# A change to a kernel

A Trainium2 kernel in raw Bass. Each change is traced through the code before it is run; then its result is given, and at the end why.

## The inputs

From the reference program:

~~~python
kernel_name = 'mk_sandwich_d2_jaxref_r4_3179f4'
~~~

The reference program's inputs, by name, type and shape:

~~~text
L0_attn_x: float32 [2, 1024, 1024]
L0_attn_Win: float32 [128, 1024]
L0_attn_bin: float32 [128]
L0_attn_ln1_w: float32 [4, 128]
L0_attn_ln1_b: float32 [4, 128]
L0_attn_phz_re: float32 [4, 128]
L0_attn_phz_im: float32 [4, 128]
L0_attn_lc_re: float32 [4, 128]
L0_attn_lc_im: float32 [4, 128]
L0_attn_sc_lin: float32 [4, 128]
L0_attn_ln2_w: float32 [4, 128]
L0_attn_ln2_b: float32 [4, 128]
L0_attn_W1: float32 [4, 512, 128]
L0_attn_b1: float32 [4, 512]
L0_attn_W2: float32 [4, 128, 512]
L0_attn_b2: float32 [4, 128]
L0_attn_lnl_w: float32 [128]
L0_attn_lnl_b: float32 [128]
L0_attn_Wout: float32 [1024, 128]
L0_attn_bout: float32 [1024]
L0_ffn_w1q: float32 [2752, 256]
L0_ffn_a1: float32 [2, 1024]
L0_ffn_b1: float32 [2752, 2]
L0_ffn_w3q: float32 [2752, 256]
L0_ffn_a3: float32 [2, 1024]
L0_ffn_b3: float32 [2752, 2]
L0_ffn_w2q: float32 [1024, 688]
L0_ffn_a2: float32 [2, 2752]
L0_ffn_b2: float32 [1024, 2]
L1_attn_Wq: float32 [1024, 1024]
L1_attn_Wkv: float32 [1024, 512]
L1_attn_Wo: float32 [1024, 1024]
L1_attn_bo: float32 [1024]
L1_ffn_W_org: float32 [1024, 1024]
L1_ffn_lora_down: float32 [8, 1024, 64]
L1_ffn_lora_up: float32 [8, 64, 1024]
L1_ffn_lora_keys: float32 [8, 128]
L1_ffn_Wq: float32 [128, 1024]
~~~

## The kernel

This version passes the check below. Parts that the changes do not touch are left out, as marked.

~~~python
from contextlib import ExitStack
import numpy as np
import concourse.bass as bass
from concourse import mybir
F32 = mybir.dt.float32
F32R = mybir.dt.float32r
ACT = mybir.ActivationFunctionType
ALU = mybir.AluOpType
AX = mybir.AxisListType.X
MUL, ADD, SUB = ALU.mult, ALU.add, ALU.subtract
NT = 16
D = 1024
# ... lines 13 to 21 left out
class Sig:
    def __init__(self, k, name, by=1, of=None, n=0):
        self.s = of.s if of else k.ctx.enter_context(k.nc.semaphore("s_" + name))
        self.by, self.n = by, n + (of.n if of else 0)
    def __call__(self, n):
        return self.s, (self.n + n) * self.by
# ... lines 28 to 39 left out
class K:
    def __init__(self, nc, ctx, io, out):
        self.nc, self.ctx, self.io, self.out = nc, ctx, io, out
# ... lines 43 to 51 left out
        self.cst_in = Sig(self, "cst_in", 16)
        self.mh = Sig(self, "mh")
        self.mine = {e: Own(Sig(self, "own_" + e)) for e in ("act", "dve")}
        self.bar = Sig(self, "bar")
# ... lines 56 to 59 left out
        self.ldx = [Sig(self, f"ldx{i}", 16) for i in range(4)]
        self.stx = [Sig(self, f"stx{i}", 16) for i in range(4)]
        self.sty = [Sig(self, f"sty{i}", 16) for i in range(4)]
# ... lines 63 to 66 left out
    def sigs(self, pre, names):
        return [Sig(self, pre + n) for n in names.split()]
# ... lines 69 to 75 left out
class Tail:
# ... lines 77 to 80 left out
        self.T = k.used["T"]
# ... lines 82 to 95 left out
    def sp_load(self, e, t):
        k, i = self.k, t % self.nx
        if t >= self.nx:
            e.wait_ge(*k.stx[i](self.places(t) - 1))
            if self.xn_dst is not None:
                e.wait_ge(*k.x_xn(self.xn(t - self.nx)))
        e.dma_start(self.xs[i], self.x_src[128 * t:128 * t + 128, :]).then_inc(k.ldx[i].s, 16)
# ... lines 103 to 177 left out
class StageA:
    def __init__(self, k, x_src, x_dst, xn_dst):
        self.k, self.x_src = k, x_src
        nc = k.nc
        with ExitStack() as ctx:
# ... lines 183 to 192 left out
            self.w1, self.w2 = sb("w1", [128, 4, 512]), sb("w2", [128, 4, 4, 128])
# ... lines 194 to 208 left out
        self.ldw = {n: Sig(k, "a_ld" + n, 16) for n in ("vec", "win", "rest", "bout")}
        (self.winh, self.winl, self.var, self.rs, self.nm, self.xn, self.tr, self.xh, self.xl, self.wmm, self.h0,
         self.rinv, self.rpow, self.rho, self.tabu, self.tab, self.center, self.keep, self.kept, self.lvar, self.eps, self.inputq, self.convq, self.power,
         self.spread, self.scale, self.affine, self.scans, self.conv, self.up, self.silu, self.down, self.add,
         self.bias, self.omm) = k.sigs(
            "a_", "winh winl var rs nm xn tr xh xl wmm h0 rinv rpow rho tabu tab center keep kept lvar eps inputq convq power spread "
            "scale affine scans conv up silu down add bias omm")
        self.then = None
# ... lines 217 to 235 left out
    def plan(self):
# ... lines 237 to 239 left out
        def ln(q, i, *after):
# ... lines 241 to 248 left out
            add("act", .8, ("affine", q, i), ("scale", q, i))
            return "affine", q, i
        for t in range(NT):
# ... lines 252 to 257 left out
            before = t - (2 if t < 8 else 1)
            add("pe", 1.8, ("tr", t), ("xn", t), ("xl", before) if before >= 0 else None, ("h0", 6) if t == 14 else None)
# ... lines 260 to 271 left out
        before = "phase", 1
        for level in range(7):
            add("dve", (2.1, 2.1, 2.1, 2.1, 2.4, 2.8, 3.5)[level], ("tabs", level), before)
            before = "tabs", level
        for level, l in ((7, 0), (7, 2), (8, 0), (8, 2), (9, 0), (9, 1), (9, 2), (9, 3)):
            add("act", {7: 1.6, 8: 2.0, 9: 1.4}[level], ("tabu", level, l), before)
            before = "tab", level, l
            add("dve", {7: 1.5, 8: 1.9, 9: 1.5}[level] + (.9 if l == 2 and level < 9 else 0), before, ("tabu", level, l))
# ... lines 280 to 306 left out
        for t in range(NT):
            q, before = t // 4, self.out_before(t)
            add("in", 1.6, ("ldx", t), ("add_", t - 4) if t >= 4 else ("tr", 12 + t), ("xn_", t - 4) if t >= 4 else None)
            add("pe", 2.2, ("out", t), ("affine", q, 8), ("bias", 0), ("y", before) if before is not None else None)
# ... lines 311 to 322 left out
        layers = "affine", 3, 8
        for c in range(6):
            over = [("affine", q, 8) for q in ((0, 1), (0, 1), (0, 1), (1, 2, 3), (2, 3), (3,))[c]]
# ... lines 326 to 355 left out
        way = {}
        def to_end(key):
            return way[key]
        needed = {key: [] for key in steps}
        for key, (_, _, after) in steps.items():
            for a in after:
                needed[a].append(key)
        left = {key: len(needed[key]) for key in steps}
        ends = [key for key in steps if not left[key]]
        while ends:
            key = ends.pop()
            way[key] = steps[key][1] + .15 + max(map(to_end, needed[key]), default=0) + (12 if key == ("affine", 3, 5) else 0)
            for a in steps[key][2]:
                left[a] -= 1
                if not left[a]:
                    ends.append(a)
        missing = {key: len(steps[key][2]) for key in steps}
        ready = {key: 0.0 for key in steps if not missing[key]}
        free, done, count = {}, {}, {}
        self.order = {e: [] for e in ("pe", "act", "dve", "pool", "in")}
        self.nth = {}
        while ready:
            first = min(max(at, free.get(steps[key][0], 0.0)) for key, at in ready.items())
            key = max((key for key, at in ready.items() if max(at, free.get(steps[key][0], 0.0)) <= first + .1), key=to_end)
            engine, cost, _ = steps[key]
            start = max(ready.pop(key), free.get(engine, 0.0))
            free[engine] = start + cost
            done[key] = start + cost + (2.5 if engine == "in" else .2)
            self.order[engine].append(key)
            if len(key) == 3:
                count[key[0]] = count.get(key[0], 0) + 1
                self.nth[key] = count[key[0]]
            for n in needed[key]:
                missing[n] -= 1
                if not missing[n]:
                    ready[n] = max(done[a] for a in steps[n][2])
    def sp(self, e):
        k, io, T = self.k, self.k.io, self.tail
        e.dma_start(self.xin[0][:, :], self.x_src[0:128, :]).then_inc(self.ldx[0].s, 16)
        e.dma_start(k.cst[:, :], io["cst"][:, 0:392]).then_inc(k.cst_in.s, 16)
        e.dma_start(k.maskw[:, 384:512], io["cst"][:, 392:520]).then_inc(k.cst_in.s, 16)
        e.dma_start(self.vec[:, :], io["vecs"]).then_inc(self.ldw["vec"].s, 16)
        e.dma_start(self.xin[1][:, :], self.x_src[128:256, :]).then_inc(self.ldx[1].s, 16)
        e.dma_start(self.win_in, io["winT"].rearrange("(c p) n -> p c n", p=128)).then_inc(self.ldw["win"].s, 16)
        for t in range(2, NT):
            if t >= 4:
                e.wait_ge(*self.tr(t - 3))
            e.dma_start(self.xin[t % 4][:, :], self.x_src[128 * t:128 * t + 128, :]).then_inc(self.ldx[t % 4].s, 16)
            if t == 7:
                e.dma_start(self.w1[:, :, :], io["w1T"].rearrange("l p n -> p l n")).then_inc(self.ldw["rest"].s, 16)
                for l in range(4):
                    e.dma_start(self.w2[:, l, :, :], io["w2T"][l].rearrange("(c p) n -> p c n", p=128)).then_inc(self.ldw["rest"].s, 16)
                e.dma_start(self.wout[:, :], io["woutT"]).then_inc(self.ldw["rest"].s, 16)
                e.dma_start(self.bo_in, io["bout"].partition_broadcast(64)).then_inc(self.ldw["bout"].s, 16)
        for t in range(4):
            e.wait_ge(*self.tr(13 + t))
            T.sp_load(e, t)
        e.wait_ge(*self.wmm(8))
        e.wait_ge(*self.tab(15))
        self.then.sp_w13(e)
        e.wait_ge(*self.conv(max(self.nth["conv", q, 2] for q in range(4))))
        self.then.sp_a2(e)
# ... lines 418 to 426 stand in the diff
                self.then.sp_first(e)
            if t == 10:
                self.then.sp_xn(e, 1)
            if t == 12:
# ... lines 431 to 439 stand in the diff
        e.wait_ge(*self.xn(t + 1))
        if t >= 8 or t >= 2:
            e.wait_ge(*self.xl(t - 1 if t < 8 else t))
        if t == 14:
            e.wait_ge(*self.h0(7))
        b = self.tr_bank(t)
        for c in range(8):
            m = e.transpose(k.PS[:, 512 * b + 128 * c:512 * b + 128 * c + 128], self.xin[t % 4][:, 128 * c:128 * c + 128],
                            k.ident)
        m.then_inc(self.tr.s, 1)
    def pe_win(self, e, g):
        xh, xl = self.xT[g % 2]
        e.wait_ge(*self.xl(2 * g + 2))
        if g == 0:
            e.wait_ge(*self.winl(1))
        if g >= 2:
            e.wait_ge(*self.h0(g - 1))
        o = self.k.bank(self.win_bank(g))[:, 0:256]
        for c in range(8):
            e.matmul(o, self.win_h[:, c, :], xh[:, c, :], start=c == 0, stop=False)
            e.matmul(o, self.win_h[:, c, :], xl[:, c, :], start=False, stop=False)
            m = e.matmul(o, self.win_l[:, c, :], xh[:, c, :], start=False, stop=c == 7)
        m.then_inc(self.wmm.s, 1)
    def pe_out(self, e, t):
        k, T, q, c, before = self.k, self.tail, t // 4, 128 * (t % 4), self.out_before(t)
        if t == 0:
            e.wait_ge(*self.bias(1))
            e.wait_ge(*self.ldw["rest"](6))
        if t % 4 == 0:
            e.wait_ge(*self.affine(self.nth["affine", q, 8]))
        if before is not None:
            e.wait_ge(*k.y_yn(T.T + before + 1))
        for s in range(2):
            o, cs = k.bank(2 * self.out_pair(t) + s), slice(512 * s, 512 * s + 512)
            e.matmul(o, self.one[:, :], self.bout[:, cs], start=True, stop=False)
            m = e.matmul(o, self.W[q]["y"][:, c:c + 128], self.wout[:, cs], start=False, stop=True)
        m.then_inc(self.omm.s, 1)
    def pe(self, e):
        e.wait_ge(*self.k.cst_in(2))
        for name, *at in self.order["pe"]:
            if name[:2] == "b_":
                self.then.first_pe(e, name, *at)
            elif name == "tr":
                self.pe_tr(e, *at)
            elif name == "win":
                self.pe_win(e, *at)
            elif name == "out":
                self.pe_out(e, *at)
            else:
                self.pe_step(e, name, *at)
    def pe_step(self, e, name, q, i):
        k, W, nth = self.k, self.W[q], self.nth
        B0 = 2 * q
        hc = self.h[:, 512 * q:512 * q + 512]
        if name == "center":
            if i % 2:
                e.wait_ge(*self.conv(nth["conv", q, i // 2]))
            elif i:
                e.wait_ge(*self.add(nth["add", q, i // 2 - 1]))
            else:
                e.wait_ge(*self.h0(2 * q + 2))
            e.matmul(k.bank(B0), k.cmat, hc, start=True, stop=True).then_inc(self.center.s, 1)
        elif name == "lvar":
            e.wait_ge(*self.keep(nth["keep", q, i]))
# ... lines 504 to 507 left out
        elif name == "spread":
            e.wait_ge(*self.power(nth["power", q, i]))
# ... lines 510 to 514 left out
        elif name == "up":
            l, m = i // 4, i % 4
            if m == 0:
                e.wait_ge(*self.affine(nth["affine", q, 2 * l + 1]))
                e.wait_ge(*self.ldw["rest"](6))
            if m >= 2:
                e.wait_ge(*self.silu(nth["hid", q, i - 2]))
            e.matmul(k.bank(B0 + m % 2), self.w1[:, l, 128 * m:128 * m + 128], W["y"][:, :], start=True,
                     stop=True).then_inc(self.up.s, 1)
        elif name == "down":
            e.wait_ge(*self.silu(nth["hid", q, 4 * i + 3]))
            e.wait_ge(*self.ldw["rest"](6))
            for m in range(4):
                r = e.matmul(k.bank(B0), self.w2[:, i, m, :], self.hid[q][:, m, :], start=m == 0, stop=m == 3)
            r.then_inc(self.down.s, 1)
    def act(self, e):
        k, T = self.k, self.tail
        own = k.mine["act"].on(e)
        for name, *at in self.order["act"]:
            if name[:2] == "b_":
                self.then.first_act(e, name, *at)
# ... lines 536 to 583 left out
    def act_step(self, e, own, name, q, i):
        k, W, nth = self.k, self.W[q], self.nth
        B0 = 2 * q
        if name == "keep":
            e.wait_ge(*self.center(nth["center", q, i]))
            e.activation(W["sq"][:, :], k.bank(B0), ACT.Square).then_inc(self.keep.s, 1)
        elif name == "kept":
            e.wait_ge(*self.center(nth["center", q, i]))
            e.copy(W["cs"][:, :], k.bank(B0)).then_inc(self.kept.s, 1)
        elif name == "affine":
            e.wait_ge(*self.scale(nth["scale", q, i]))
# ... lines 595 to 598 left out
            e.activation(W["y"][:, :], W["cs"][:, :], f, scale=w, bias=b).then_inc(self.affine.s, 1)
        elif name == "hid":
            m = i % 4
            e.wait_ge(*self.up(nth["up", q, i]))
            e.activation(self.hid[q][:, m, :], k.bank(B0 + m % 2), ACT.Silu, bias=self.V("b1", i)).then_inc(self.silu.s, 1)
    def dve(self, e):
        k, T = self.k, self.tail
# ... lines 606 to 609 left out
        for name, *at in self.order["dve"]:
            if name[:2] == "b_":
                self.then.first_dve(e, name, *at)
# ... lines 613 to 687 left out
        T = [tmp[:, 512 * i:512 * i + 4 * n].rearrange("p (l n) -> p l n", l=4) for i in range(4)]
# ... lines 689 to 731 left out
    def dve_step(self, e, own, name, q, i):
        k, W, nth = self.k, self.W[q], self.nth
# ... lines 734 to 736 left out
        if name == "eps":
            e.wait_ge(*self.lvar(nth["lvar", q, i]))
            e.tensor_scalar(self.vs[:, q, 0:4], k.bank(B0 + 1)[:, 0:4], EPS, None, ADD).then_inc(self.eps.s, 1)
        elif name == "scale":
            e.wait_ge(*self.spread(nth["spread", q, i]))
            e.wait_ge(*self.kept(nth["kept", q, i]))
            e.tensor_tensor(W["cs"][:, :], W["cs"][:, :], k.bank(B0 + 1), MUL).then_inc(self.scale.s, 1)
        elif name == "inputs":
            e.wait_ge(*self.affine(nth["affine", q, 2 * i]))
            e.wait_ge(*self.tab(self.tabs[9, i] if q % 2 else 11))
            self.cos_at[q, i] = own(e.tensor_tensor(W["a1"][:, :], W["y"][:, :], self.cosT[:, i, ts], MUL))
        elif name == "scans":
# ... lines 749 to 753 left out
            else:
                n1, n2 = self.W[q - 1]["SA"][:, 511:512], self.W[q - 1]["SB"][:, 511:512]
                e.wait_ge(*self.scans(2 * nth["scans", q - 1, i]))
            own.wait(self.cos_at[q, i])
            e.wait_ge(*self.inputq(nth["inputq", q, i]))
            e.tensor_tensor_scan(W["SA"][:, :], rb, W["a1"][:, :], n1, MUL, ADD).then_inc(self.scans.s, 1)
            e.tensor_tensor_scan(W["SB"][:, :], rb, W["cs"][:, :], n2, MUL, ADD).then_inc(self.scans.s, 1)
        elif name == "convp":
            e.wait_ge(*self.scans(2 * nth["scans", q, i]))
            self.conv_at[q, i] = own(e.tensor_tensor(W["a1"][:, :], W["SA"][:, :], self.cosT[:, i, ts], MUL))
        elif name == "conv":
            own.wait(self.conv_at[q, i])
            e.wait_ge(*self.convq(nth["convq", q, i]))
# ... lines 767 to 770 left out
        elif name == "add":
            e.wait_ge(*self.down(nth["down", q, i]))
            e.scalar_tensor_tensor(out=hc, in0=k.bank(B0), scalar=self.V("b2", i), in1=hc, op0=ADD,
                                   op1=ADD).then_inc(self.add.s, 1)
    def pool(self, e):
        k, T = self.k, self.tail
        e.wait_ge(*k.mh(1))
        for name, *at in self.order["pool"]:
            if name[:2] == "b_":
                self.then.first_pool(e, name, *at)
# ... lines 781 to 787 left out
            elif name == "power":
                q, i = at
                e.wait_ge(*self.eps(self.nth["eps", q, i]))
                e.tensor_tensor(self.vs[:, q, 4:8], self.vs[:, q, 0:4], k.mhalf[:, 0:4], ALU.pow).then_inc(self.power.s, 1)
            elif name == "inputq":
                q, i = at
                W, ts = self.W[q], slice(512 * (q % 2), 512 * (q % 2) + 512)
                e.wait_ge(*self.affine(self.nth["affine", q, 2 * i]))
                e.wait_ge(*self.tab(self.tabs[9, i] if q % 2 else 11))
                e.tensor_tensor(W["cs"][:, :], W["y"][:, :], self.sinT[:, i, ts], MUL).then_inc(self.inputq.s, 1)
            elif name == "convq":
                q, i = at
                W, ts = self.W[q], slice(512 * (q % 2), 512 * (q % 2) + 512)
                e.wait_ge(*self.scans(2 * self.nth["scans", q, i]))
                e.tensor_tensor(W["cs"][:, :], W["SB"][:, :], self.sinT[:, i, ts], MUL).then_inc(self.convq.s, 1)
            elif name == "yrs":
                T.pool_y(e, *at)
            elif name == "xrs":
                T.pool_x(e, *at)
            elif name == "add_":
                T.add(e, *at)
MS = [115] * 5 + [113]
NS = [4 * m for m in MS]
C0 = [4 * 115 * c for c in range(6)]
class StageB:
    def __init__(self, k, first, x_src, xn_src, x_dst, xn_dst):
        self.k, self.first, self.xn_src = k, first, xn_src
        self.then = None
        nc = k.nc
        with ExitStack() as ctx:
            def sb(name, shape, dt=F32):
                return ctx.enter_context(nc.sbuf_tensor("b_" + name, shape, dt))
            with nc.sbuf_tensor("b_w13", [128, 4 * FH], F32) as w13:
                self.w13 = w13
            self.w13l, self.w13h = sb("w13l", [128, 4 * FH], F32R), sb("w13h", [128, 4 * FH], F32R)
            self.bx = sb("bx", [96, FH], F32R)
            self.a13, self.sel = sb("a13", [128, 8, 32]), sb("sel", [128, 2, 96])
            self.xnb = sb("xn", [128, 1024])
            self.xT = sb("xT", [128, 8, 128])
            self.a2 = sb("a2", [128, 2 * FH])
            self.xs = sb("xs", [128, 2, 128])
            self.xsh, self.xsl = sb("xsh", [128, 2, 2, 128], F32R), sb("xsl", [128, 2, 2, 128], F32R)
            self.usb = sb("usb", [128, 128])
            self.ux, self.ur = sb("ux", [96, 2, 2, 128], F32R), sb("ur", [96, 2, 128], F32R)
            self.g = [sb(f"g{i}", [128, 460]) for i in range(3)]
            self.prod = [sb("pr0", [128, 460])]
            with nc.sbuf_tensor("b_bx_in", [96, FH], F32) as bx_in:
                self.bx_in = bx_in
            self.prod.append(sb("pr1", [128, 460]))
            self.u2 = sb("u2", [128, 2, 6])
            self.gf, self.g2 = sb("gf", [128, 6, 115]), sb("gp", [128, 230])
            self.gfh, self.gfl = sb("gfh", [128, 6, 128], F32R), sb("gfl", [128, 6, 128], F32R)
            with nc.sbuf_tensor("b_w2", [128, 6, 1024], F32) as w2:
                self.w2 = w2
            self.w2l, self.w2h = sb("w2l", [128, 6, 1024], F32R), sb("w2h", [128, 6, 1024], F32R)
            self.xr = [sb(f"x{i}", [128, 1024]) for i in range(2)]
            self.yr = [sb(f"y{i}", [128, 1024]) for i in range(2)]
        self.ldc, self.ldb, self.lda, self.ld2 = (Sig(k, "b_ld" + n, 16) for n in "cba2")
        self.ldn, self.ldw = Sig(k, "b_ldn", 16), Sig(k, "b_ldw", 16)
        (self.whi_s, self.wlop_s, self.wlod_s, self.bhi_s, self.blo_s, self.w2hi_s, self.w2lo_s, self.tr_s, self.xt_s, self.fold_s, self.usb_s, self.xsum_s, self.xhi_s, self.xlo_s,
         self.low_s, self.lowc_s, self.lowd_s, self.up_s, self.silu_s, self.gate_s, self.gf_s, self.u2_s, self.u2r_s,
         self.gtr_s, self.ghi_s, self.glo_s, self.down_s) = k.sigs(
            "b_", "whi wlop wlod bhi blo w2hi w2lo tr xt fold usb xsum xhi xlo low lowc lowd up silu gate gf u2 u2r gtr ghi glo down")
        self.tail = Tail(k, [x[:, :] for x in self.xr], [y[:, :] for y in self.yr], x_src, x_dst, xn_dst)
    def chunk(self, w, c):
        return w[:, 4 * C0[c]:4 * C0[c] + 4 * NS[c]].rearrange("p (v c n) -> p v c n", v=2, c=2)
    def sp_w13(self, e):
        for c in range(6):
            cols = slice(4 * C0[c], 4 * C0[c] + 4 * NS[c])
            e.dma_start(self.w13[:, cols], self.k.io["w13"][:, cols]).then_inc(self.ldc.s, 16)
    def sp_first(self, e):
        io = self.k.io
        self.sp_xn(e, 0)
        e.dma_start(self.bx_in[:, :], io["bx"]).then_inc(self.ldb.s, 16)
        e.dma_start(self.a13[:, :, :], io["a13T"].rearrange("(c p) n -> p c n", p=128)).then_inc(self.ldw.s, 16)
# ... lines 863 to 870 stand in the diff
        e.dma_start(self.xnb[:, :], self.xn_src[128 * t:128 * t + 128, :]).then_inc(self.ldn.s, 16)
    def sp(self, e):
        T = self.tail
        for t in range(NT):
            T.sp_load(e, t)
            if t + 3 < NT:
                self.sp_xn(e, t + 3)
            if t > 13:
                self.then.sp_first(e, 2 * t - 28)
            T.sp_store_x(e, t)
            if t > 13:
                self.then.sp_first(e, 2 * t - 27)
            T.sp_store_xn(e, t)
        T.sp_end(e)
    def pe_trans(self, e, t, hf):
        k, o = self.k, self.k.bank(5)
        if hf == 0:
            e.wait_ge(*self.ldn(t + 1))
            if t > 0:
                e.wait_ge(*self.lowd_s(t))
            else:
                first = self.first.tail
                e.wait_ge(*k.y_yn(first.T + 13))
        else:
            e.wait_ge(*self.xt_s(2 * t + 1))
        for c in range(4):
            cc = 4 * hf + c
            m = e.transpose(o[:, 128 * c:128 * c + 128], self.xnb[:, 128 * cc:128 * cc + 128], k.ident)
        m.then_inc(self.tr_s.s, 1)
    def pe_fold(self, e, t):
        e.wait_ge(*self.xt_s(2 * t + 2))
        if t == 0:
            e.wait_ge(*self.ldw(2))
        o = self.k.bank(5)
        for c in range(8):
            g = c % 4
            m = e.matmul(o[32 * g:32 * g + 32, 0:128], self.a13[:, c, :], self.xT[:, c, :], start=c < 4, stop=c >= 4,
                         skip_group_check=True)
        m.then_inc(self.fold_s.s, 1)
    def pe_low(self, e, t):
        e.wait_ge(*self.usb_s(t + 1))
        o = self.k.bank(5)
        for v in range(2):
            m = e.matmul(o[0:96, 128 * v:128 * v + 128], self.sel[:, v, :], self.usb[:, :], start=True, stop=True)
        m.then_inc(self.low_s.s, 1)
    def pe_up(self, e, t, c):
        k, p, par, n = self.k, 6 * t + c, t % 2, NS[c]
        if c == 0:
            e.wait_ge(*self.xlo_s(t + 1))
        if t == 0:
            e.wait_ge(*self.wlop_s(min(2 * c + 2, 6)))
            if c > 2:
                e.wait_ge(*self.wlod_s(2 * c - 4))
            if c < 2:
                e.wait_ge(*k.y_yn(self.first.tail.T + 14 + c))
        if p >= 2:
            e.wait_ge(*self.gate_s(p - 1))
        wh, wl = self.chunk(self.w13h, c), self.chunk(self.w13l, c)
        for v in range(2):
            o = k.bank(2 * (p % 2) + v)[:, 0:n]
            for i in range(2):
                e.matmul(o, self.xsh[:, par, i, :], wh[:, v, i, :], start=i == 0, stop=False)
                e.matmul(o, self.xsh[:, par, i, :], wl[:, v, i, :], start=False, stop=False)
                e.matmul(o, self.xsl[:, par, i, :], wh[:, v, i, :], start=False, stop=False)
            if c == 0 and v == 0:
                e.wait_ge(*self.lowd_s(t + 1))
            if t == 0 and c % 2 == 0 and v == 0:
                e.wait_ge(*self.blo_s(c // 2 + 1))
            m = e.matmul(o, self.ux[:, par, v, :], self.bx[:, C0[c]:C0[c] + n], start=False, stop=True)
        m.then_inc(self.up_s.s, 1)
    def pe_gtr(self, e, t, i):
        k, o = self.k, self.k.bank(4)
        if 2 * t + i > 0:
            e.wait_ge(*self.glo_s(2 * t + i))
        if i == 0:
            e.wait_ge(*self.gf_s(12 * t + 8))
        else:
            e.wait_ge(*self.gf_s(12 * t + 12))
            e.wait_ge(*self.u2r_s(t + 1))
        for c in range(4 * i, 4 + 2 * i):
            m = e.transpose(o[0:115, 128 * (c % 4):128 * (c % 4) + 128], self.gf[:, c, :], k.ident)
        m.then_inc(self.gtr_s.s, 1)
    def pe_down(self, e, t, s):
        if s == 0:
            e.wait_ge(*self.glo_s(2 * t + 2))
            if t == 0:
                e.wait_ge(*self.w2lo_s(6))
            e.wait_ge(*self.k.y_yn(self.tail.T + t))
        o = self.k.bank(6 + s)
        for c in range(6):
            a, b = self.gfh[0:115, c, :], self.gfl[0:115, c, :]
            u, v = self.w2h[0:115, c, 512 * s:512 * s + 512], self.w2l[0:115, c, 512 * s:512 * s + 512]
            e.matmul(o, a, u, start=c == 0, stop=False)
            e.matmul(o, a, v, start=False, stop=False)
            m = e.matmul(o, b, u, start=False, stop=c == 5)
        m.then_inc(self.down_s.s, 1)
    def first_pe(self, e, name, i):
        if name == "b_tr":
            self.pe_trans(e, i // 2, i % 2)
        elif name == "b_fold":
            self.pe_fold(e, i)
        elif name == "b_low":
            self.pe_low(e, i)
        else:
            self.pe_up(e, 0, i)
    def pe(self, e):
        for t in range(1, NT):
            for c in range(6):
                self.pe_up(e, t, c)
                if c in (0, 2):
                    self.pe_gtr(e, t - 1, c // 2)
                if t + 1 < NT:
                    if c in (1, 2):
                        self.pe_trans(e, t + 1, c - 1)
                    if c == 3:
                        self.pe_fold(e, t + 1)
                    if c == 4:
                        self.pe_low(e, t + 1)
                if c in (3, 4):
                    self.pe_down(e, t - 1, c - 3)
        for i in range(2):
            self.pe_gtr(e, 15, i)
        for s in range(2):
            self.pe_down(e, 15, s)
# ... lines 995 to 1007 stand in the diff
                e.wait_ge(*self.k.stx[t % 4](T.places(t)))
        e.copy(self.w2h[0:115, i, :], self.w2[0:115, i, :]).then_inc(self.w2hi_s.s, 1)
    def act_xt(self, e, t, hf):
        e.wait_ge(*self.tr_s(2 * t + hf + 1))
        if hf == 0 and t > 0:
            e.wait_ge(*self.fold_s(t))
            e.wait_ge(*self.xsum_s(3 * t))
        e.copy(self.xT[:, 4 * hf:4 * hf + 4, :], self.k.bank(5).rearrange("p (c n) -> p c n", c=4)).then_inc(self.xt_s.s, 1)
    def act_usb(self, e, t):
        e.wait_ge(*self.fold_s(t + 1))
        if t > 0:
            e.wait_ge(*self.low_s(t))
        e.copy(self.usb[:, :], self.k.bank(5)[:, 0:128]).then_inc(self.usb_s.s, 1)
    def act_xhi(self, e, t):
        e.wait_ge(*self.xsum_s(3 * t + 3))
        if t >= 2:
            e.wait_ge(*self.up_s(6 * (t - 1)))
        e.copy(self.xsh[:, t % 2, :, :], self.xs[:, :, :]).then_inc(self.xhi_s.s, 1)
    def act_low(self, e, t):
        e.wait_ge(*self.low_s(t + 1))
        if t > 0:
            e.wait_ge(*self.lowd_s(t))
        if t >= 2:
            e.wait_ge(*self.up_s(6 * (t - 1)))
        o = self.k.bank(5)[:, 0:256].rearrange("p (v n) -> p v n", v=2)
        e.copy(self.ux[0:64, t % 2, :, :], o[0:64])
        e.copy(self.ur[64:96, :, :], o[64:96]).then_inc(self.lowc_s.s, 1)
    def act_silu(self, e, t, c):
        p = 6 * t + c
        e.wait_ge(*self.up_s(p + 1))
        if p >= 3:
            e.wait_ge(*self.u2_s(2 * p - 4))
            e.wait_ge(*self.gf_s(2 * p - 5))
        e.activation(self.g[p % 3][:, 0:NS[c]], self.k.bank(2 * (p % 2))[:, 0:NS[c]], ACT.Silu).then_inc(self.silu_s.s, 1)
    def act_ghi(self, e, t, i):
        e.wait_ge(*self.gtr_s(2 * t + i + 1))
        if i == 0 and t > 0:
            e.wait_ge(*self.down_s(2 * t))
        n = 4 - 2 * i
        e.copy(self.gfh[0:115, 4 * i:4 * i + n, :], self.k.bank(4)[0:115, 0:128 * n].rearrange("p (c n) -> p c n", c=n)
               ).then_inc(self.ghi_s.s, 1)
    def first_act(self, e, name, i):
        if name == "b_whi":
            self.act_whi(e, i)
        elif name == "b_bhi":
            self.act_bhi(e, i)
        elif name == "b_xt":
            self.act_xt(e, i // 2, i % 2)
        elif name == "b_usb":
            self.act_usb(e, i)
        elif name == "b_xhi":
            self.act_xhi(e, i)
        elif name == "b_lowc":
            self.act_low(e, i)
        else:
            self.act_silu(e, 0, i)
    def act(self, e):
        T, y = self.tail, self.k.bank(6, 2)
        for t in range(1, NT):
            for c in range(6):
                self.act_silu(e, t, c)
# ... lines 1069 to 1083 left out
                if t == 1 and c == 5:
                    first = self.first.tail
                    for u in (14, 15):
                        e.wait_ge(*self.k.sty[u % 2](first.stores(u)))
# ... lines 1088 to 1092 left out
        for n in range(2):
            self.then.act_w(e, n)
        self.then.act_x(e, 0)
        T.act_y(e, 15, y)
        self.then.act_x(e, 1)
# ... lines 1098 to 1104 left out
    def w2lo(self, e, i):
        e.wait_ge(*self.w2hi_s(i + 1))
        e.tensor_tensor(self.w2l[0:115, i, :], self.w2[0:115, i, :], self.w2h[0:115, i, :].bitcast(F32), SUB
# ... lines 1108 to 1126 left out
    def dve_acc(self, e, t, c):
# ... lines 1128 to 1130 left out
        if t == 0 and c == 0:
            e.wait_ge(*self.lda(1))
# ... lines 1133 to 1166 left out
    def dve(self, e):
        T, y = self.tail, self.k.bank(6, 2)
# ... lines 1169 to 1199 left out
        for n in range(2):
            self.then.dve_w(e, n)
        e.wait_ge(*self.down_s(32))
        T.dve_y(e, own, 15, y)
        self.then.dve_x(e, 0)
# ... lines 1205 to 1207 left out
        self.then.dve_x(e, 1)
# ... lines 1209 to 1240 left out
        T = self.tail
# ... lines 1242 to 1253 left out
        T.pool_y(e, 15)
        T.pool_x(e, 15)
ROUNDS = [(kt, max(128 * kt, 512 * half), 512 * half + 512) for half in range(2) for kt in range(4 * half + 4)]
MAXES = [(t, s, min(128 * t + 128, s + 512)) for t in range(8) for s in range(0, 128 * t + 128, 512)]
SCALE = float(1.0 / 32 ** 0.5)
SLOTS = [(r, g) for r in range(12) for g in range(4)]
HEADS = (0, 2, 4, 6, 1, 3, 5, 7)
LEAD = 12
def q_slots(first, step0, second, step1):
    return [first + step0 * n for n in range(8)] + [second + step1 * n for n in range(8)]
def q_job(o):
    return o, q_slots(48 * o - 112, 2, 48 * o - 94, 2), (48 * o - 95, 48 * o - 73)
JOBS = [("K0", None, None), ("K1", None, None), (0, None, None), (1, None, None), (2, None, None)]
JOBS += [q_job(3), q_job(4), q_job(5), (6, q_slots(172, 2, 188, 2), (194, 204)),
         ("K2", q_slots(208, 1, 218, 1), (217, 227)), (7, q_slots(231, 1, 241, 1), (242, 260)), q_job(8), q_job(9), q_job(10),
         ("K3", q_slots(405, 1, 415, 1), (414, 424)), (11, q_slots(428, 1, 438, 2), (437, 453)), q_job(12), q_job(13),
         q_job(14), q_job(15)]
JOB = {job[0]: n for n, job in enumerate(JOBS)}
RELOAD = [239 + 2 * n for n in range(4)] + [255 + 2 * n for n in range(4)] + [263 + 3 * n for n in range(8)]
WO = [642, 676, 683, 690]
WO_DVE = [728, 730, 732, 734]
WO_IN = [S - 4 for S in WO] + [697, 698, 699, 700]
LAST = [(14, r) for r in range(7, 12)] + [(15, r) for r in range(6, 12)]
BY_ROUND = (4, 5, 14, 15)
POOL_W = {(4, 8): JOB[7] + 1, (8, 9): JOB[11] + 1}
class StageC:
    def __init__(self, k, before, xn_src):
        self.k, self.before, self.xn_src = k, before, xn_src
        nc = k.nc
        with ExitStack() as ctx:
            def sb(name, shape, dt=F32):
                return ctx.enter_context(nc.sbuf_tensor("c_" + name, shape, dt))
            self.Q4, self.K4 = sb("Q4", [128, 12, 1024], F32R), sb("K4", [128, 8, 1024], F32R)
            with ExitStack() as early:
                self.x1l = early.enter_context(nc.sbuf_tensor("c_x1l", [128, 4, 1024], F32R))
                xin = [early.enter_context(nc.sbuf_tensor(f"c_xin{i}", [128, 1024], F32)) for i in range(2)]
            self.P = sb("P", [128, 3, 4, 512])
            self.raw = sb("raw", [128, 8, 128])
            self.V = sb("V", [128, 8, 2, 8, 32])
            with ExitStack() as late:
                wo7, _, wo5, wo6 = (late.enter_context(nc.sbuf_tensor(f"c_wo{c}", [128, n], F32))
                                    for c, n in ((7, 1024), (4, 512), (5, 1024), (6, 1024)))
            self.wo_raw = [self.raw[:, :, :].rearrange("p c n -> p (c n)")] * 5 + [wo5[:, :], wo6[:, :], wo7[:, :]]
            self.qh, self.ql = sb("qh", [128, 2, 512], F32R), sb("ql", [128, 512], F32R)
            self.wh, self.wl = sb("wh", [128, 8, 128], F32R), sb("wl", [128, 8, 128], F32R)
            self.mT = [sb(f"mT{i}", [32, 128], F32R) for i in range(2)]
            self.cH, self.cS = sb("cH", [128, 1024]), sb("cS", [128, 1024])
            with ExitStack() as early:
                self.wh2, self.wl2 = (early.enter_context(nc.sbuf_tensor(f"c_w{i}2", [128, 8, 128], F32R)) for i in "hl")
            self.S = sb("S", [128, 4, 512])
            self.xth, self.xtl = sb("xth", [128, 8, 1024], F32R), sb("xtl", [128, 8, 1024], F32R)
        self.then = None
        self.maskw = k.maskw
        self.mc = k.cmat[:, 0:64].rearrange("p (i g t) -> p i g t", i=2, g=4)
        self.rs = k.cmat[:, 64:80]
        self.xin = [xin[0][:, :], xin[1][:, :], self.cH[:, :], self.cS[:, :]]
        self.x1h, self.x1m = self.Q4[:, 0:8, :], self.Q4[:, 8:12, :]
        self.raws = {1: self.V[:, 6:8, :, :, :].rearrange("p a b g d -> p (a b g d)").rearrange("p (c n) -> p c n", c=8)}
        self.wvh = [self.K4[:, 4 * q, :].rearrange("p (c n) -> p c n", c=4) for q in range(2)]
        self.wvl = [self.K4[:, 4 * q + 2, :].rearrange("p (c n) -> p c n", c=4) for q in range(2)]
        self.x1_d = nc.dram_tensor("x1_d", (2, 128, 8, 1024), F32, kind="Internal").ap()
        (self.given_s, self.xtr_s, self.xhi_s, self.xlo_s, self.vmm_s, self.vcp_s, self.qmm_s, self.qhi_s, self.qlo_s,
# ... lines 1316 to 1322 stand in the diff
        self.den, self.ctx = [Sig(k, f"c_den{i}", 16) for i in range(2)], [Sig(k, f"c_ctx{i}", 16) for i in range(2)]
        self.x1st, self.x1ld = Sig(k, "c_x1st", 16), [Sig(k, f"c_x1ld{i}", 16) for i in range(2)]
        self.wod = [Sig(k, "c_wod", 16, s, n) for s, n in zip(self.x1ld + self.k4, (8, 8, 48, 48))]
        self.tables()
    def tables(self):
        self.step_at, self.evac_at, self.place_at, self.split_at = {}, {}, {}, {}
        for n, (what, slots, place) in enumerate(JOBS):
            if slots:
                for q, S in enumerate(slots):
                    self.step_at[S] = (n, q)
                self.evac_at[slots[7] + 1], self.evac_at[slots[15] + 1] = (n, 0), (n, 1)
                self.place_at[place[0]], self.place_at[place[1]] = (n, 0), (n, 1)
                soon = n + 1 < len(JOBS) and JOBS[n + 1][1][0] < slots[15] + 8
                for q in range(4):
                    self.split_at.setdefault(slots[15] + 2 + q // (2 if soon else 1), []).append((n + 1, q))
        self.bank_of, self.held_by = {}, {}
        given, keeps = [None] * 3, []
        def turn(o, a):
            b = keeps.pop(0)
            self.bank_of[o, a], self.held_by[o, a] = (3, 4, 6)[b], given[b]
            given[b] = o, a
            return b
        keeps += range(3)
        for o, a in [(0, a) for a in range(48)] + [(0, 48)] + [(1, a) for a in range(LEAD)]:
            keeps.append(turn(o, a))
        for o in range(16):
            for s in range(48):
                A = 48 * o + s + 48 + LEAD
                if A < 768:
                    keeps.append(turn(A // 48, A % 48))
                if s == 38 and o < 15:
                    keeps.append(turn(o + 1, 48))
                if s == 5 and o > 0:
                    keeps.append(turn(o, 50))
                if o in BY_ROUND and s == 9:
                    kept = turn(o, 49)
                if o in BY_ROUND and s == 21:
                    keeps.append(kept)
                if o not in BY_ROUND and s == 20:
                    keeps.append(turn(o, 49))
        turn(16, 50)
    def turn_bank(self, o, a):
        return self.k.bank(self.bank_of[o, a])
    def weight(self, n):
        io = self.k.io
        if n < 2:
            return io["wv"][:, 128 * n:128 * n + 128]
        what = JOBS[n - 1][0]
        if n == 2 or what in ("K2", "K3"):
            b = 0 if n == 2 else 1
            return io["wk"][:, 128 * b:128 * b + 128]
        j = HEADS[what % 8]
        return io["wq"][:, 128 * j:128 * j + 128]
    @staticmethod
    def piece_of(n):
        return 2 if n < 2 else n + 1
    @staticmethod
    def pieces(n):
        return n + 1 if n < 7 else 4 * n - 17
    @staticmethod
    def job_bank(n, part):
# ... lines 1384 to 1394 left out
    def adds(o, r, piece=1):
        first = 10 * o - 4 * sum(b < o for b in BY_ROUND)
        return first + (r + piece if r == 1 else r + 1 if r < 6 else r - (5 if o in BY_ROUND else 1))
# ... lines 1398 to 1408 left out
    def sp_wo(self, e, c):
# ... lines 1410 to 1418 left out
        e.dma_start(self.wo_raw[c], self.k.io["wo"][128 * c:128 * c + 128, :]).then_inc(done.s, 16)
    def sp_x(self, e, u):
# ... lines 1421 to 1423 left out
        e.dma_start(self.xin[u % 4], self.xn_src[128 * t:128 * t + 128, :]).then_inc(self.xld[u % 4].s, 16)
# ... lines 1425 to 1432 left out
    def place(self, e, n, part, heads):
# ... lines 1434 to 1436 left out
        if what in ("K0", "K1", "K2", "K3"):
            first = (1, 0, 0, 1)[int(what[1])]
# ... lines 1439 to 1443 left out
            for g in heads:
                j, s = 2 * g + first, slice(32 * g, 32 * g + 32)
# ... lines 1446 to 1489 left out
    FINISH = (8, 12, 20, 24, 42), (8, 12, 13, 16, 36)
    def finish_at(self, S, step):
        first, second = ((S - f[step]) // 48 if (S - f[step]) % 48 == at else -1 for f, at in zip(self.FINISH, (16, 0)))
        return 2 * first if first >= 0 else 2 * second - 1 if second > 0 else None
    def sp_first(self, e, i):
        B = self.before
# ... lines 1496 to 1512 left out
    def sp(self, e):
# ... lines 1514 to 1529 left out
        for o in range(16):
            for s in range(48):
                S = 48 * o + s
# ... lines 1533 to 1545 left out
                if S == 722:
                    self.then.sp_first(e)
        self.sp_finish(e, 30, 4)
        self.then.sp_second(e)
# ... lines 1550 to 1553 left out
    def pe_x(self, e, u):
        k, bk = self.k, 2 * (u % 2)
        e.wait_ge(*self.xld[u % 4](u // 4 + 1))
        if u == 0:
            e.wait_ge(*self.before.gate_s(96))
# ... lines 1559 to 1583 left out
    def pe_job(self, e, n, q):
        what, slots, _ = JOBS[n]
        part, c = q // 8, q % 8
        if c == 0:
# ... lines 1588 to 1595 left out
            if n == 0:
                e.wait_ge(*self.k.y_yn(self.before.tail.T + 16))
# ... lines 1598 to 1677 left out
    def pe(self, e):
# ... lines 1679 to 1696 left out
        for o in range(16):
            for s, (r, g) in enumerate(SLOTS):
                S = 48 * o + s
# ... lines 1700 to 1800 left out
    def act(self, e):
# ... lines 1802 to 1823 left out
        for o in range(16):
            for s, (r, g) in enumerate(SLOTS):
                S = 48 * o + s
# ... lines 1827 to 1846 left out
                if S in (733, 735):
                    self.then.act_hi(e, 0, (S - 733) // 2)
# ... lines 1849 to 1905 left out
    def dve_job(self, e, n, part):
        e.wait_ge(*self.qhi_s(2 * n + part + 1))
        before = [(0, 0)] if (n, part) == (0, 1) else [(0, 1)] if (n, part) == (1, 0) else \
            [(n - 1, part)] if 2 <= n < 5 or (n, part) == (5, 0) else [(n - 1 + part, 1 - part)] if n >= 5 else []
        for m in before:
# ... lines 1911 to 1930 left out
    def dve(self, e):
        k = self.k
        for u in range(16):
            if u > 1:
                self.dve_x(e, u)
            if u == 4:
                e.wait_ge(*k.x_xn(self.before.tail.xn(15)))
# ... lines 1938 to 1954 left out
        for o in range(16):
            for s in range(48):
                S = 48 * o + s
# ... lines 1958 to 1978 left out
                if S == 738:
                    self.then.first_dve(e)
# ... lines 1981 to 1987 left out
    def pool(self, e):
        S = self.S
        e.wait_ge(*self.k.x_rs(self.before.tail.xn(15)))
# ... lines 1991 to 2030 left out
class StageD:
    def __init__(self, k, first, before, x_src, x_mid, xn_mid, x_dst):
        self.k, self.before, self.xn_mid, self.x_mid = k, before, xn_mid, x_mid
        nc = k.nc
        with ExitStack() as ctx:
# ... lines 2036 to 2051 left out
            self.wo = before.xth, before.xtl
            self.W = [w0, self.wo]
        self.ldi = [Sig(k, f"d_ldi{i}", 16) for i in range(2)]
        self.ldb, self.ldd, self.ldo, self.ldu = (Sig(k, "d_ld" + n, 16) for n in "bdou")
        self.bias, self.whi, self.wlo, self.xhi, self.xlo, self.out, self.sums, self.acc_s = k.sigs(
            "d_", "bias whi wlo xhi xlo out sums acc")
        self.cd, self.cp, self.ca, self.ups, self.eff, self.sum, self.tr = (
            Sig(k, "d", 1, s, NT) for s in (first.var, first.rs, first.nm, first.xn, first.tr, first.xh, first.xl))
        xs, ys = [x[:, :] for x in self.xr], [y[:, :] for y in self.yr]
        self.T = Tail(k, xs, ys, x_src, x_mid, xn_mid), Tail(k, xs, ys, x_mid, x_dst, None)
# ... lines 2062 to 2073 left out
        T, t = self.T[0], u - NT
        e.wait_ge(*k.sty[t % 3](T.stores(t)))
        e.dma_start(self.inr[u % 2][:, :], self.xn_mid[src:src + 128, :]).then_inc(self.ldi[u % 2].s, 16)
    def sp_x(self, e, u):
        k, (T, t) = self.k, self.tail(u)
        if NT <= u < NT + 3:
            first, last = self.T[0], NT - 3 + (t - 1) % 3
            e.wait_ge(*k.stx[t](first.places(last)))
            e.wait_ge(*k.x_xn(first.xn(last)))
        if u >= NT:
            first = self.T[0]
            e.wait_ge(*k.stx[t % 3](first.places(t)))
        T.sp_load(e, t)
    def sp_org(self, e, c):
        if c > 0:
            e.wait_ge(*self.wlo(c))
        e.dma_start(self.org[:, :], self.k.io["worgT"][128 * (c % 8):128 * (c % 8) + 128, :]).then_inc(self.ldo.s, 16)
    def sp_first(self, e):
        C = self.before
# ... lines 2093 to 2097 left out
        e.dma_start(self.org[0:64, :], self.k.io["bo"].partition_broadcast(64)).then_inc(self.ldb.s, 16)
        self.sp_in(e, 1)
        self.sp_x(e, 0)
    def sp_second(self, e):
        C = self.before
# ... lines 2103 to 2107 left out
    def sp(self, e):
        k, io = self.k, self.k.io
        for u in range(2 * NT + 1):
            if 0 < u < 2 * NT - 2:
                self.sp_in(e, u + 2)
            for a, src in {1: [(self.wqT, "lwqT")], 2: [(self.up, "up")], 3: [(self.dn, "dnT")]}.get(u, ()):
                e.dma_start(a[:, :, :], io[src].rearrange("(c p) n -> p c n", p=128)).then_inc(self.ldd.s, 16)
            if u == 4:
                e.dma_start(self.keyT[:, :], io["keyT"]).then_inc(self.ldd.s, 16)
# ... lines 2117 to 2128 left out
            if u == NT:
                e.wait_ge(*self.eff(8))
                e.dma_start(self.up[:, :, :], io["up"].rearrange("(c p) n -> p c n", p=128)).then_inc(self.ldu.s, 16)
# ... lines 2132 to 2144 left out
    def pe_out(self, e, u, half):
        k, (T, t) = self.k, self.tail(u)
# ... lines 2147 to 2155 left out
        if half == 0 and u == 0:
            e.wait_ge(*self.before.wlo_s(self.before.pieces(len(JOBS) + 4)))
            e.wait_ge(*self.before.wo_s(8))
        if half == 0 and u == 1:
            e.wait_ge(*self.before.evs_s(32))
            e.wait_ge(*self.before.evv_s(32))
# ... lines 2162 to 2208 left out
    def pe(self, e):
        for u in range(2 * NT):
            for half in range(2):
                self.pe_out(e, u, half)
                if u == 0 and half == 0:
                    self.before.pe_sum(e, 31)
# ... lines 2215 to 2232 left out
    def act_y(self, e, u):
        k, (T, t) = self.k, self.tail(u)
        if NT <= u < NT + 3:
            first, last = self.T[0], NT - 3 + (t - 1) % 3
            e.wait_ge(*k.sty[t](first.stores(last)))
# ... lines 2238 to 2247 left out
    def act(self, e):
        for u in range(2 * NT + 1):
# ... lines 2250 to 2257 left out
            if u == 0:
                self.before.act_evac(e, 31, 1)
# ... lines 2260 to 2310 left out
    def first_dve(self, e):
        C = self.before
        e.wait_ge(*C.score_s(720))
        e.wait_ge(*C.amax_s(720))
        load_bias(e, self.k.mine["dve"].on(e), self.bo, self.one, self.org, self.ldb(1), self.bias)
        for half in range(2):
            self.dve_lo(e, 0, half)
    def dve(self, e):
        k = self.k
        own = k.mine["dve"].on(e)
        for u in range(2 * NT + 1):
            if 0 < u < 2 * NT:
                self.dve_lo(e, u, 1)
            if u == 1:
                self.before.dve_rec(e, 31)
# ... lines 2326 to 2345 left out
    def pool(self, e):
        k = self.k
        for u in range(2 * NT):
            T, t = self.tail(u)
            T.pool_y(e, t)
            if u == 0:
                self.before.pool_mul(e, 31)
# ... lines 2353 to 2365 left out
def program(nc, io, out):
    with ExitStack() as ctx:
        k = K(nc, ctx, io, out)
        x, s = io["x"], k.scr
        stages = [StageA(k, x, s[0], s[1])]
        stages.append(StageB(k, stages[0], s[0], s[1], s[2], s[3]))
        stages[0].then = stages[1]
        stages.append(StageC(k, stages[1], s[3]))
        stages[1].then = stages[2]
        stages.append(StageD(k, stages[0], stages[2], s[2], s[4], s[5], out))
        stages[2].then = stages[3]
# ... lines 2377 to 2402 left out
def lay_out(i):
# ... lines 2404 to 2436 left out
    d["w2x"] = np.concatenate([g["L0_ffn_w2q"].T, g["L0_ffn_b2"].T])
# ... lines 2438 to 2456 left out
def kernel(**inputs):
# ... lines 2458 to 2461 left out
    io = {n: nc.dram_tensor("in_" + n, a.shape, mybir.dt.from_np(a.dtype), kind="ExternalInput").ap()
          for n, a in arrays.items()}
    out = nc.dram_tensor("out_0", (2048, D), F32, kind="ExternalOutput").ap()
    program(nc, io, out)
    r = run(nc, [{"in_" + n: a for n, a in arrays.items()}], core_ids=[0])
    return r.results[0]["out_0"].reshape(2, 1024, D)
~~~

## The check

Each version is built for the chip and then run in the instruction-level simulator with its race detector on. The run must end, and the outputs must be finite and agree with the reference within bounds. A version can fail by a data race, a semaphore race, a deadlock, NaN or inf, wrong values, a read of memory that it has not written, or a refusal by the build. The simulator fills memory that was never written with NaN and refuses most reads of bytes that still belong to an earlier tile. The race detector takes semaphore waits and drains, with what follows from them, as order. Queue order serves between TensorE's matmuls and transposes, except in the row-tile case below; on another engine it does not order a compute instruction's write after an earlier compute instruction's read, whatever the distance. It also counts as data races, when nothing orders them, two engines on one PSUM bank and 32-partition quadrant, reads included; two matmuls from different row tiles of one tiling mode into one bank and quadrant; and two Pool instructions in which different Q7 cores both read or both write the same 16 partitions, the cores being counted from each operand's start partition. A wait on an engine's compute instruction covers its earlier compute instructions. Most reads of SBUF or PSUM bytes last written under another tensor's name are refused, padding included.

## Change 1, to the kernel above

~~~diff
--- before.py
+++ after.py
@@ -418,9 +418,9 @@
         for t in range(NT):
             T.sp_store_x(e, t)
             T.sp_store_xn(e, t)
-            if t + 4 < NT:
-                T.sp_load(e, t + 4)
-            if t == 8:
+            if 0 < t < NT - 3:
+                T.sp_load(e, t + 3)
+            if t == 9:
                 e.wait_ge(*self.affine(self.nth["affine", 3, 8]))
                 for u in (6, 7):
                     e.wait_ge(*k.sty[u % 2](T.stores(u)))
@@ -431,9 +431,11 @@
                 e.wait_ge(*self.omm(NT))
                 for u in (10, 11):
                     e.wait_ge(*k.sty[u % 2](T.stores(u)))
-                self.then.sp_w2(e)
             if t == 13:
                 self.then.sp_xn(e, 2)
+            if t > 11 and t < 15:
+                for c in range(2):
+                    self.then.sp_w2(e, 2 * t - 24 + c)
         T.sp_end(e)
     def pe_tr(self, e, t):
         k = self.k
@@ -863,8 +865,8 @@
         e.dma_start(self.sel[:, :, :], io["sel"]).then_inc(self.ldw.s, 16)
     def sp_a2(self, e):
         e.dma_start(self.a2[:, :], self.k.io["a2"].partition_broadcast(128)).then_inc(self.lda.s, 16)
-    def sp_w2(self, e):
-        e.dma_start(self.w2[0:115, :, :], self.k.io["w2x"].rearrange("(c p) n -> p c n", p=115)).then_inc(self.ld2.s, 16)
+    def sp_w2(self, e, c):
+        e.dma_start(self.w2[0:115, c, :], self.k.io["w2x"][115 * c:115 * c + 115, :]).then_inc(self.ld2.s, 16)
     def sp_xn(self, e, t):
         if t > 0:
             e.wait_ge(*self.tr_s(2 * t))
@@ -995,13 +997,14 @@
     def act_whi(self, e, c):
         cols = slice(4 * C0[c], 4 * C0[c] + 4 * NS[c])
         e.wait_ge(*self.ldc(6))
+        e.wait_ge(*self.first.affine(self.first.nth["affine", 3, 8]))
         e.copy(self.w13h[:, cols], self.w13[:, cols]).then_inc(self.whi_s.s, 1)
     def act_bhi(self, e, i):
         cols = slice(920 * i, min(920 * i + 920, FH))
         e.wait_ge(*self.ldb(1))
         e.copy(self.bx[:, cols], self.bx_in[:, cols]).then_inc(self.bhi_s.s, 1)
     def act_w2hi(self, e, i):
-        e.wait_ge(*self.ld2(1))
+        e.wait_ge(*self.ld2(6))
         if i > 3:
             T = self.first.tail
             for t in (12, 13):
@@ -1316,7 +1319,7 @@
          self.whi_s, self.wlo_s, self.amax_s, self.mx_s, self.mtr_s, self.mtc_s, self.score_s, self.exp_s, self.diag_s,
          self.pair_s, self.psum_s, self.pv_s, self.sum_s, self.evv_s, self.evs_s, self.rec_s, self.mul_s, self.wo_s) = k.sigs(
             "c_", "given xtr xhi xlo vmm vcp qmm qhi qlo whi wlo amax mx mtr mtc score exp diag pair psum pv sum evv evs rec mul wo")
-        self.xld = [Sig(k, "c_x", 16, s, n) for s, n in ((before.ldc, 6), (before.ldb, 1), (before.lda, 1), (before.ld2, 1))]
+        self.xld = [Sig(k, "c_x", 16, s, n) for s, n in ((before.ldc, 6), (before.ldb, 1), (before.lda, 1), (before.ld2, 6))]
         self.wld = [Sig(k, f"c_wld{i}", 16) for i in range(2)]
         self.placed, self.k4 = ([Sig(k, f"c_{n}{part}", 16) for part in range(2)] for n in ("placed", "k4"))
         self.mrow = [Sig(k, f"c_mrow{i}", 16) for i in range(2)]
~~~

### Trace

1. The diff, hunk by hunk.
- `StageA.sp`: tail loads change from `t + 4` to `t + 3`, for `0 < t < NT - 3`. The block ending in `self.then.sp_first(e)` moves from `t == 8` to `t == 9`. `sp_w2` leaves `t == 12` and becomes two calls at each of t = 12, 13, 14. It touches xs slots, `ldx`, `stx`, `sty`, `ldn`, `ldb`, `ldw`, `ld2`.
- `sp_w2(e, c)`: one 115-row piece of `w2x` into `w2[0:115, c, :]`, +16 on `ld2` each.
- `act_whi`: a new wait on `self.first.affine(self.first.nth["affine", 3, 8])`.
- `act_w2hi`: waits `ld2(6)` instead of `ld2(1)`.
- `StageC.xld`: the base for the reused `ld2` semaphore goes from 1 to 6.

2. Tail loads. Old trips t = 0..11 load 4..15. The new guard gives t = 1..12, so tiles 4..15 again, each once. First trip: t = 1 loads 4 into slot 0, with `e.wait_ge(*k.stx[i](self.places(t) - 1))` inside `sp_load`; store of tile 0 was issued at t = 0. Middle: t = 7 loads 10. Last: t = 12 loads 15 into slot 3, whose previous tile 11 was stored at t = 11. Is a load now behind a store that needs it? Store t needs tile t, which is loaded at trip t - 3, or before the loop for 0..3. No cycle there, and the waits guarding the slot are unchanged.

3. Does the wait at t = 10 now sit ahead of a load it needs? `sp_xn(e, 1)` waits `tr_s(2)`, and `pe_trans` for tile 0 waits `k.y_yn(first.T + 13)`, so tail tile 12 must have passed its y stage. Tile 12 was loaded at t = 9 and tile 13 at t = 10, both before that wait. Tile 14 now follows it, where before it preceded it. Could Pool, in its planned order, run `add_` 14 before `yrs` 12? The lines that place these steps are left out, so this stays open, not a finding.

4. `sp_first` at t = 9. It follows waits on `affine(3, 8)` and on the stores of 6 and 7, all issued by then. `sp_xn(e, 1)` at t = 10 still comes after `sp_xn(0)`. `pe_trans(0)` already waits for tile 12's y, later than trip 9's stores, so the delay of `ldn` makes no cycle on PE. `b_bhi` waits `ldb(1)` on ACT; its place in the plan is left out.

5. `w2` pieces. 2 * t - 24 + c gives 0, 1 at t = 12; 2, 3 at t = 13; 4, 5 at t = 14. Source rows run to 115 * 5 + 115 = 690, the six pieces of 115 partitions that the old rearrange used. Destination `[115, 1024]` and source `[115, 1024]` agree. The first piece still follows `omm(NT)` and the stores of tiles 10 and 11, which guarded the old load; later pieces follow too. Should several DMAs on one semaphore make a partial wait? The Trainium skill's DMA page warns that an intermediate count does not say which bytes landed, but `ld2(6)` is 96, the total of the six, so every one has landed.

6. The reused semaphore. `xld[3]` uses `before.ld2` with n = 6, so `xld[3](1)` is (6 + 1) * 16 = 112. The six pieces give 96 and the next load 112. With the old base of 1 it would have been met early; the new base matches.

7. `act_whi`. The new line waits on ACT for a semaphore whose increments come from ACT: `e.activation(W["y"][:, :], W["cs"][:, :], f, scale=w, bias=b).then_inc(self.affine.s, 1)`. `self.nth[key]` is the ordinal of the step in the planned order, so the wait needs `("affine", 3, 8)` to be already issued on ACT. If any `b_whi` is earlier in `self.order["act"]`, ACT waits for its own later instruction. The Trainium skill's PSUM page gives the ScalarE queue as strict FIFO, so nothing behind the wait can run.

8. Does the plan hold every `b_whi` behind `affine(3, 8)`? The diff does not alter `plan`. Printed: `over = [("affine", q, 8) for q in ((0, 1), (0, 1), (0, 1), (1, 2, 3), (2, 3), (3,))[c]]`. For chunks 0, 1 and 2 that names only quarters 0 and 1; quarter 3 enters at chunk 3. The name `layers = "affine", 3, 8` stands just above, and the `add` lines that use either are left out. If `layers` were attached to all six chunks, the separate `(3,)` for chunk 5 would add nothing; a per-chunk list has use only where early chunks may precede quarter 3. The six-way split matches the six `b_whi` pieces.

9. Would the scheduler put chunk 0 ahead? `plan` takes any ready key startable within .1 of the earliest start, so an idle ACT takes a ready `b_whi` even at low `to_end`. Data is early: `self.then.sp_w13(e)` is issued after `wmm(8)` and `tab(15)`, before the tail. Quarter 3's chain is long: affine steps 0..8 with PE, DVE and Pool in turn, and its scans wait quarter 2's, leaving ACT gaps. Quarters 0 and 1 feed out tiles 0..7, and SP meets `affine(3, 8)` only around tile 8. The 12 added at `("affine", 3, 5)` raises quarter 3's earlier steps, which could bring it forward; it does not fill the gaps between dependent steps, and `affine(3, 8)` follows that point without the bonus.

10. Was the wait needed for order? The previous version ran `b_whi` with `ldc(6)` only and passes; nothing in the diff changes what lies under `w13h`. So the line adds no missing order and only adds a self-wait. If `affine(3, 8)` precedes all chunks, the wait is met trivially.

11. Consequence if chunk 0 comes first: ACT stops at `b_whi` 0; quarter 3's next `keep` or `affine` never issues; `scale`, `center` and the later layers stop; SP stops at trip 9 on `self.affine(...)`; Pool and PE starve. All is in waits, so the first failure is a hang, with no earlier race found.

12. Weighing. The loads, the `w2` pieces and the semaphore base close. The deciding access is the ACT self-wait in `act_whi`: the printed `over` table lets chunks 0..2 be planned before `affine(3, 8)`, though the `add` line is not printed. The weaker suspicion of step 3 would also be a hang. The forecast is a deadlock, with a pass remaining if the plan places every chunk after quarter 3's last affine.

Verdict before the run: it deadlocks (chance of passing: 32 in 100).

### Result

The version deadlocked.

~~~text
DeadlockException: Deadlock detected!
simulate(): machine quiescent with 33 timeline(s) still parked — deadlock:
  core 0 I-130: parked on SemWait { wait: SyncWait { sync_type: semaphore, id: 125, ant_name: Some("s_x_xn"), wait_mode: sem_ge_imm, wait_value: Some(4), wait_reg: None }, receive_overhead_ns: 0 }
  core 0 I-14148: parked on SemWait { wait: SyncWait { sync_type: semaphore, id: 156, ant_name: Some("s_a_affine"), wait_mode: sem_ge_imm, wait_value: Some(36), wait_reg: None }, receive_overhead_ns: 8 }
  core 0 I-19105: parked on SemWait { wait: SyncWait { sync_type: semaphore, id: 156, ant_name: Some("s_a_affine"), wait_mode: sem_ge_imm, wait_value: Some(33), wait_reg: None }, receive_overhead_ns: 11 }
  core 0 I-24124: parked on SemWait { wait: SyncWait { sync_type: semaphore, id: 171, ant_name: Some("s_b_whi"), wait_mode: sem_ge_imm, wait_value: Some(1), wait_reg: None }, receive_overhead_ns: 35 }
[cut]
~~~

## Trying a fix

Steps 7 and 11 found it. `s_a_affine` at 36 is four quarters times nine affines, the new `act_whi` wait; `s_b_whi` at 1 shows chunk 0 never issued. The 33 and `s_x_xn` waits likely starve behind it. Removing the self-wait restores progress; another count cannot help.

~~~diff
--- before.py
+++ after.py
@@ -998,5 +998,4 @@
         cols = slice(4 * C0[c], 4 * C0[c] + 4 * NS[c])
         e.wait_ge(*self.ldc(6))
-        e.wait_ge(*self.first.affine(self.first.nth["affine", 3, 8]))
         e.copy(self.w13h[:, cols], self.w13[:, cols]).then_inc(self.whi_s.s, 1)
     def act_bhi(self, e, i):
~~~

`act_whi` again waits only on `ldc(6)`, as in the passing version, and the diff moves none of the memory under `w13h`. The later tail loads, `sp_first` at trip 9 and the six `w2` pieces stay. The remaining risk is a deadlock that the first one hid: an engine whose left-out plan reaches `b_bhi` or a tail step before SP can issue its load. The counts 96 and 112 on `ld2` agree, so a pass is more likely. Chance of passing: 72 in 100.

The patched version failed with a data race.

~~~text
RaceCondition: Single-core race (core 0)
WRITE(b_w13h) without proper synchronization with prior op READ(a_cs3) which is Activation instruction #262, but this WRITE is only synchronized with Activation instructions through #261.
Prior Instruction I-14218 : ACT Activation wait:S[s_a_scale]>=36 out=[dt.float32@a_y3_set:[[512, 128], [1, 512]]] in=[dt.float32@a_cs3_set:[[512, 128], [1, 512]], dt.float32@a_vec_set+58:[[59, 128], [1, 1]], dt.float32@a_vec_set+57:[[59, 128], [1, 1]], 0] func=ActivationFunctionType.Identity  update:S[s_a_affine]++1
Current Instruction I-14227 : ACT TensorCopy wait:S[s_b_ldc]>=96 out=[dt.float32r@b_w13h_set+9200:[[11008, 128], [1, 1808]]] in=[dt.float32@b_w13_set+9200:[[11008, 128], [1, 1808]]]  update:S[s_b_whi]++1
~~~

### A second try, on top of the first

The first fault is gone, and the first patch fell short: step 10's claim that the wait adds no order is wrong for chunk 5. Offset 9200 is 4 * 4 * 115 * 5 and 1808 is 4 * 4 * 113, so `b_whi` 5 overwrites what affine 36 read in `a_cs3`; ACT is ordered only through #261, one short of #262. `ldc(6)` supplies no such order, since SP loads `w13` early. Likely an ACT wait on a DMA issued behind SP's `affine(3, 8)` wait gave it before; the change moved that wait from trip 8 to 9 and the tail loads with it. A repair needs a wait on affines already queued ahead of each chunk. Counting them in `order["act"]` covers all six chunks and can never name a later instruction, as the constant 36 did for chunk 0.

~~~diff
--- before.py
+++ after.py
@@ -998,4 +998,6 @@
         cols = slice(4 * C0[c], 4 * C0[c] + 4 * NS[c])
         e.wait_ge(*self.ldc(6))
+        order = self.first.order["act"]
+        e.wait_ge(*self.first.affine(sum(key[0] == "affine" for key in order[:order.index(("b_whi", c))])))
         e.copy(self.w13h[:, cols], self.w13[:, cols]).then_inc(self.whi_s.s, 1)
     def act_bhi(self, e, i):
~~~

Chunk 5 stands after affine 36 on ACT, so its count is 36 and the reported read is ordered. Every count names only ACT's own earlier instructions, so the new wait cannot close a cycle. The `w13l` writers that wait on `whi` inherit the order. The key `("b_whi", c)` follows from how `act` unpacks the order. What remains is another access that leaned on SP's old trip 8, or a later deadlock around the moved loads. Chance of passing: 77 in 100.

The patched version passed the check.

The pass confirms that chunk 5 needed a wait behind the last affine, and that the key `("b_whi", c)`, inferred from how `act` unpacks the order, exists. The patch cures both faults. The reported race asks only for the wait at chunk 5; "A repair needs a wait on affines already queued ahead of each chunk" goes further than the message, which shows no race at chunks 0 to 4. "another count cannot help" was false: a count per chunk works. What protected chunk 5 before stays a guess at left-out lines; the patched version was not run on a chip.

## Why change 1 failed

The Trainium skill's PSUM page decides the deadlock: the ScalarE queue is strict FIFO, so an ACT wait for ACT's own later increment is never met. The `over` table in `plan` names only quarters 0 and 1 for chunks 0 to 2, which leaves room for a chunk ahead of `affine(3, 8)`. A chip would hang too (not run).

The race that the first try uncovered has its own rule. On ACT, queue order does not order a write after an earlier read; a wait that follows the read's completion, or a drain, must stand between them. Before the change `act_whi` held only `ldc(6)`, so the order came from elsewhere. The loads do not explain the loss: every load that SP issued behind its wait on `affine(3, 8)` is still behind it. Of SP's DMAs in the loop, only the stores of tile 9 moved from behind that wait to ahead of it. A wait on one of those stores, on ACT or on an engine that ACT waits for, may have carried the order, but the lines that would show it are not printed. The added wait was thus needed at chunk 5 and fatal at chunk 0.

The trace in hindsight. The forecast was right, by the right cause. Steps 7 and 8 decided it: an ACT wait for ACT's own later increment, allowed by the `over` table. Step 10 is false in "the line adds no missing order": without the line, chunk 5 raced with the last affine's read. It looked for a change in what lies under `w13h`, but the diff also moved SP's wait on `affine(3, 8)` past the stores of tile 9, and an order can run through such a wait and the DMAs behind it. Step 11 is likely false in "SP stops at trip 9 on `self.affine(...)`": the wait shown on `s_x_xn` is at 4, which fits SP halting around tile 3, though the message does not name the engine. Step 9's ACT gaps were a guess, since some costs and most `add` lines are left out. The patched version keeps the tail loads, the six `w2` pieces and the `ld2` base of 6, and passes. That closes step 3's doubt for this check, and agrees with steps 5 and 6.

To carry over. When a wait is added to a step that a planner orders, find which engine increments that semaphore; if it is the waiting engine, check that every planned copy of the step comes after the awaited instruction. Before calling such a wait needless, check whether the same change moved a wait, or a DMA from one side of a wait to the other, that gave the order before.
